# A change to a kernel

A Trainium2 kernel in raw Bass. Each change is traced through the code before it is run; then its result is given, and at the end why.

## The inputs

From the reference program:

~~~python
kernel_name = 'mk_gnn_preln_d2_gnn_r8_89a80f'
~~~

The reference program's inputs, by name, type and shape:

~~~text
x: float32 [6250, 64]
src: int32 [206250]
dst: int32 [206250]
edge_attr_64: float32 [206250, 64]
edge_weight: float32 [206250]
L0_gnn_W1: float32 [128, 64]
L0_gnn_b1: float32 [64]
L0_gnn_W2: float32 [64, 64]
L0_gnn_b2: float32 [64]
L0_gnn_U1: float32 [128, 64]
L0_gnn_c1: float32 [64]
L0_gnn_U2: float32 [64, 64]
L0_gnn_c2: float32 [64]
~~~

## The kernel

This version passes the check below. Parts that the changes do not touch are left out, as marked.

~~~python
from contextlib import ExitStack
import concourse.bass as bass
from concourse import mybir
ALU = mybir.AluOpType
ACT = mybir.ActivationFunctionType
F32 = mybir.dt.float32
I32 = mybir.dt.int32
AX_X = mybir.AxisListType.X
ds = bass.ds
P = 128
D = 64
T = 8
GE = P * T
W = 40
RING = 3
TWO = 2
NP = 125
BLK = 5
CN = NP * BLK
BC = BLK * D
WT = 6
FAR = -20000.0
ROUND = 12582912.0
SLACK = 31.0
STAGE = 4
HOTS = 8
AHEAD = 4
SPLIT = 3
PIECES = 10
SLOTS = 4
ALONE = 6
def steps(eng, count, unroll, body):
    assert count % unroll == 0
    for slot in range(unroll):
        body(slot, slot)
    with eng.Fori(1, count // unroll) as turn:
        for slot in range(unroll):
            body(turn * unroll + slot, slot)
def piped(eng, count, unroll, stages, between=None, alone=None):
    assert count % unroll == 0
    longest = max(lag for lag, _ in stages)
    alone = alone or -(-max(longest, 1) // unroll) * unroll
    def step(c, s):
        for lag, body in stages:
            if not isinstance(c, int) or 0 <= c - lag < count:
                body(c - lag, (s - lag) % unroll)
# ... lines 47 to 55 left out
def unrolled(count, stages, at, between):
    for c in range(count + max(lag for lag, _ in stages)):
        if c == at:
            between()
        for lag, body in stages:
            if 0 <= c - lag < count:
                body(c - lag, (c - lag) % 2)
# ... lines 63 to 66 left out
    def step(c, s):
        for lag, body in stages:
            if not isinstance(c, int) or 0 <= c - lag < count:
                body(c - lag, (s - lag) % unroll)
# ... lines 71 to 77 left out
def wait_step(eng, sem, g, each=1):
    if not isinstance(g, int) or g >= 0:
        eng.wait_ge(sem, (g + 1) * each)
def wait_count(eng, sem, n):
    if n > 0:
        eng.wait_ge(sem, n)
def build(nc, x, src, dst, edge_attr, edge_weight, w1, b1, w2, b2, u1, c1, u2, c2, out):
    N = x.shape[0]
    E = src.shape[0]
    NB = N // NP
    CHUNKS = NB // BLK
    FULL = E // GE
    GROUPS = FULL + 1
    OVERLAP = FULL * GE - (E - GE)
    HALF = (GROUPS // 2 + 1, GROUPS // 2 - 1)
    BATCHES = GROUPS // 2
    TILES = GROUPS * T
    COLS = 2 * T * WT
    GC = T * WT
    ROW = NB * GC
    KEYS = NB * WT
    PARAMETERS = 9
    WINDOWS = -(-N // W)
    assert GROUPS % 2 == 0 and HALF[0] % 2 == 0 and max(HALF) <= P and KEYS <= 512
    assert N == NB * NP and NB == CHUNKS * BLK and CHUNKS % 2 == 0 and FULL % RING == 0
    per_group = N * GE / E
    SUMMED = [min(GROUPS, -int(-(CN * (c + 1) + SLACK) // per_group) + 1) for c in range(CHUNKS)]
    READY = [SUMMED[c] + 6 for c in range(CHUNKS)]
    def ready_for(b):
        return sum(READY[c] <= 2 * b + 2 for c in range(CHUNKS - 1))
    def direct_upto(b):
        return sum(ready_for(i) > 0 for i in range(b + 1))
    def pieces(b):
        low = ready_for(b)
        first = [(low, low + 1)] if low % 2 else []
        return first + [(c, c + 2) for c in range(low + low % 2, CHUNKS, 2)]
    FIRST_PIECE = [sum(len(pieces(i)) for i in range(b)) for b in range(BATCHES + 1)]
    LAST_BATCH = [(SUMMED[c] - 1) // 2 for c in range(CHUNKS)]
    table1 = nc.dram_tensor("table1", (N, D), F32, kind="Internal").ap()
    table2 = nc.dram_tensor("table2", (N, D), F32, kind="Internal").ap()
    adjacency = [nc.dram_tensor(f"adjacency{h}", (HALF[h], P, ROW), F32, kind="Internal").ap() for h in range(2)]
    partial = nc.dram_tensor("partial", (BATCHES, P, COLS), F32, kind="Internal").ap()
    with ExitStack() as ctx:
        def sb(name, shape, dt=F32):
            return ctx.enter_context(nc.sbuf_tensor(name, shape, dt))
        def psum(name, shape):
            return ctx.enter_context(nc.psum_tensor(name, shape, F32))
        def sem(name):
            return ctx.enter_context(nc.semaphore(name))
        x_all = sb("x_all", [NP, NB * D])
        h2 = sb("h2", [NP, NB * D])
        cent = h2[:, :]
        row_all = h2[:, :]
        row_sum = sb("row_sum", [NP, NB])
        mean = sb("mean", [NP, NB])
# ... lines 133 to 142 left out
        tiles = stage[:, 0:STAGE * ROW].rearrange("p (s h c) -> p s h c", s=STAGE, h=NB)
# ... lines 144 to 182 left out
        key_now = sb("key_now", [P, T])
        bld = sb("bld", [P, HOTS * (P + KEYS)])
        assert PIECES * 4 * BLK * GC <= STAGE * ROW
        hot_w = bld[:, 0:HOTS * P].rearrange("p (s e) -> p s e", s=HOTS)
        hot_key = bld[:, HOTS * P:].rearrange("p (s c) -> p s c", s=HOTS)
        s_back = bld[:, 0:SLOTS * COLS].rearrange("p (s c) -> p s c", s=SLOTS)
        u_side = bld[:, 512:512 + 2 * P].rearrange("p (s c) -> p s c", s=2)
        u_turn = bld[:, 768:768 + 2 * D].rearrange("p (s f) -> p s f", s=2)
        place_hot = bld[:, 896:896 + 4 * W].rearrange("p (s c) -> p s c", s=2)
        iota_key = sb("iota_key", [P, KEYS])
        s_stage = sb("s_stage", [P, 2, COLS])
        ident = sb("ident", [P, P])
        ones = sb("ones", [P, P])
        iota = sb("iota", [P, 2 * W])
        eps = sb("eps", [P, 1])
        w1a = sb("w1a", [D + 1, D])
        w1b2 = sb("w1b2", [P, P])
        w2b = sb("w2b", [D + 1, D])
        w2bT = sb("w2bT", [D, D + 1])
        w2u = sb("w2u", [D + 1, D])
        u1a = sb("u1a", [D + 1, D])
        u1b = sb("u1b", [D, D])
        u2_s = sb("u2_s", [D + 1, D])
        twice = sb("twice", [P, D])
        pair = [psum(f"pair{i}", [P, 2, 512]) for i in range(4)]
        ea_bank = pair[0][:, 0, :]
        q_bank = pair[0][:, 1, :]
        sum_bank = pair[1][:, 0, :]
        mid_bank = pair[1][:, 1, :]
        build_bank = [pair[2][:, 0, :], pair[2][:, 1, :], pair[3][:, 0, :]]
        u_bank = [pair[3][:, 1, 0:COLS], pair[3][:, 0, 0:COLS]]
        turn_bank = pair[2][:, 0, 0:D]
        add_bank = pair[2][0:D, 1, 0:2 * W]
        def wide(slot):
            return pair[slot][0:D, :, :].rearrange("f b n -> f (b n)")[:, 0:BLK * P].rearrange(
                "f (b n) -> f b n", n=P)
        def tall(slot):
            return pair[2][0:NP, slot, 0:BC]
        x_loaded = [sem(f"x_loaded{c}") for c in range(CHUNKS)]
        w1_loaded = sem("w1_loaded")
        src_loaded = sem("src_loaded")
        dst_loaded = sem("dst_loaded")
# ... lines 225 to 284 left out
        acc_added = sem("acc_added")
# ... lines 286 to 288 left out
        tile_kept = sem("tile_kept")
        adj_stored = [sem(f"adj_stored{s}") for s in range(STAGE)]
        direct_done = sem("direct_done")
        direct_kept = sem("direct_kept")
        s_stored = [sem(f"s_stored{s}") for s in range(2)]
        g_made = sem("g_made")
        g_staged = sem("g_staged")
        up_made = sem("up_made")
        x1_made = sem("x1_made")
# ... lines 298 to 320 left out
        def blocks(dram, c):
            return dram[ds(c * CN, CN), :].rearrange("(b p) f -> p b f", p=NP)
        def chunked(t, c):
            return t[:, ds(c * BC, BC)]
        def by_block(ap):
            return ap.rearrange("p (b f) -> p b f", f=D)
        def of_chunk(ap, c):
            return ap[:, ds(c * BLK, BLK)]
        def spread(ap, n):
            return ap.rearrange("p (b o) -> p b o", o=1).to_broadcast([ap.shape[0], ap.shape[1], n])
        def edge_row(place):
            return E - GE if isinstance(place, int) and place == 0 else (place - 1) * GE
        def first_of(h):
            return h * HALF[0]
        def gathered_wait(eng, g, slot, before):
            turns = -(-(before - slot) // RING) if before else 0
            if isinstance(g, int):
                eng.wait_ge(gathered[slot], (g // RING + 1 + turns) * 16 * T)
            else:
                eng.wait_ge(gathered[slot], ((g - slot) // RING + 1 + turns) * 16 * T)
        def kept_group(g):
            return (adjacency[0], g) if g < HALF[0] else (adjacency[1], g - HALF[0])
        def half_of(bank, i):
            return bank[i % 2 * D:(i % 2 + 1) * D, :]
        def load_x(eng, c):
            eng.dma_start(by_block(chunked(x_all, c)), blocks(x, c)).then_inc(x_loaded[c], 16)
        def load_groups(eng, tile, dram, loaded):
            split = (HALF[0] - 1) * GE
            for h, g0, n, start in ((0, 1, HALF[0] - 1, 0), (1, 0, HALF[1], split)):
                many = n // 16 * 16
                of = dram[start:start + n * GE].rearrange("(g e) -> g e", e=GE)
                eng.dma_start(tile[g0:g0 + many, h, :], of[0:many, :]).then_inc(loaded, 16)
                eng.dma_start(tile[g0 + many:g0 + n, h, :], of[many:n, :]).then_inc(loaded, 16)
            eng.dma_start(tile[0:1, 0, :], dram[E - GE:E].rearrange("(o e) -> o e", o=1)).then_inc(loaded, 16)
        block = ctx.enter_context(nc.Block())
        @block.sync
        def _(sp):
            for c in range(CHUNKS):
                load_x(sp, c)
            def load_ea(g, slot):
                wait_step(sp, ea_turned, g - TWO)
                rows_of = edge_attr[ds(edge_row(g), GE), :].rearrange("(t p) f -> p t f", p=P)
                sp.dma_start(ea_ring[:, slot, :].rearrange("p (t f) -> p t f", f=D),
                             rows_of).then_inc(ea_loaded[slot], 16)
            def store_t1(c, slot):
                wait_step(sp, t1_staged, c)
                sp.dma_start(blocks(table1, c), by_block(chunked(row_all, c))).then_inc(t1_stored[slot], 16)
# ... lines 368 to 371 left out
            def store_adjacency(g):
                skip = ready_for(g // 2) * BLK * GC
                sp.wait_ge(tile_kept, (g + 1) * T)
                dram, at = kept_group(g)
                sp.dma_start(dram[at, :, skip:ROW], stage[:, g % STAGE * ROW + skip:(g % STAGE + 1) * ROW]
                             ).then_inc(adj_stored[g % STAGE], 16)
            def store_partial(b):
                n = direct_upto(b)
                sp.wait_ge(direct_kept, n)
                sp.dma_start(partial[b, :, :], s_stage[:, n % 2, :]).then_inc(s_stored[n % 2], 16)
            def load_partial(b):
                n = direct_upto(b) - 1
                if n >= SLOTS:
                    sp.wait_ge(piece_used, FIRST_PIECE[b - SLOTS + 1])
                sp.dma_start(s_back[:, n % SLOTS, :], partial[b, :, :]).then_inc(s_loaded[n % SLOTS], 16)
            def load_piece(b, n, low, high):
                slot = n % PIECES
                if n >= PIECES:
                    sp.wait_ge(piece_used, n - PIECES + 1)
                width = (high - low) * BLK * GC
                dram, at = kept_group(2 * b)
                sp.dma_start(piece[:, slot, 0:2 * width].rearrange("p (g w) -> p g w", g=2),
                             dram[at:at + 2, :, low * BLK * GC:high * BLK * GC].rearrange("g p w -> p g w")).then_inc(piece_loaded[slot], 16)
            def store_out(c, slot):
                wait_step(sp, out_staged, c)
                sp.dma_start(blocks(out, c), by_block(chunked(x_all, c))).then_inc(out_stored[slot], 16)
            def fast_groups():
                for g in range(SLOTS):
                    load_ea(g, g % TWO)
                for s in range(GROUPS + 4):
                    if 1 <= s <= GROUPS:
                        store_adjacency(s - 1)
                    if s % 2 == 0 and s >= 4:
                        b = s // 2 - 2
                        if b < BATCHES and ready_for(b):
                            store_partial(b)
                    if SLOTS <= s + 4 < GROUPS:
                        load_ea(s + 4, s % TWO)
            def fast_end():
                sp.wait_ge(direct_kept, direct_upto(BATCHES - 1))
                for s in range(STAGE):
                    sp.wait_ge(adj_stored[s], 16 * len(range(s, GROUPS, STAGE)))
                for s in range(2):
                    n = direct_upto(BATCHES - 1)
# ... lines 416 to 427 left out
            def store_t2(c, slot):
                wait_step(sp, h2_staged, c)
                sp.dma_start(blocks(table2, c), by_block(chunked(row_all, c))).then_inc(t2_stored[slot], 16)
# ... lines 431 to 445 left out
        def _(pool):
# ... lines 447 to 453 left out
            pool.iota(iota[:, :], [[1, 2 * W]], base=0, channel_multiplier=0,
                      allow_small_or_imprecise_dtypes=True).then_inc(consts_set, 1)
            pool.memset(bad[:, :], 0.0).then_inc(consts_set, 1)
            pool.memset(t_stage[:, :, :], 1.0).then_inc(consts_set, 1)
# ... lines 458 to 469 left out
            pool.iota(least[:, :], [[HALF[0], 2]], base=-1, channel_multiplier=1,
                      allow_small_or_imprecise_dtypes=True).then_inc(consts_set, 1)
            pool.memset(t_cols[:, :, :], FAR).then_inc(consts_set, 1)
            pool.iota(col_off[:, :, :], [[W, 2], [0, T], [1, WT]], base=0, channel_multiplier=0,
                      allow_small_or_imprecise_dtypes=True).then_inc(consts_set, 1)
            pool.wait_ge(consts_set, 13)
            pool.memset(hT[D:D + 1, :], 1.0).then_inc(ones_set, 1)
# ... lines 477 to 479 left out
            pool.iota(iota_key[:, :], [[1, KEYS]], base=0, channel_multiplier=0,
                      allow_small_or_imprecise_dtypes=True).then_inc(iotas_set, 1)
            pool.wait_ge(src_loaded, 80)
            for h in range(2):
# ... lines 484 to 498 left out
            def gather(table, g, slot):
                for t in range(T):
                    pool.indirect_dma_start(
                        out=rows[:, slot, t, :], out_offset=None, in_=table,
                        in_offset=bass.IndirectOffsetOnAxis(ap=idx[:, g, t:t + 1], axis=0),
                    ).then_inc(gathered[slot], 16)
            def gather1(g):
                if g >= RING:
                    pool.wait_ge(pre_made, g - RING + 1)
                gather(table1, g, g % RING)
            def gather2(g):
                if g >= RING:
                    pool.wait_ge(group_done, GROUPS + g - RING + 1)
                gather(table2, g, g % RING)
# ... lines 513 to 531 left out
        def _(act):
            def square(n):
                def body(c, slot):
                    wait_step(act, ln_cent, c + (n - 1) * CHUNKS)
                    act.activation(sq[:, slot, :], chunked(cent, c), ACT.Square).then_inc(ln_sq, 1)
                return body
            def root(n):
                def body(c, slot):
                    wait_step(act, ln_var, c + (n - 1) * CHUNKS)
                    act.activation(of_chunk(std, c), of_chunk(var, c), ACT.Sqrt, bias=eps[0:NP, :],
                                   scale=1.0 / D).then_inc(ln_std, 1)
                return body
# ... lines 544 to 548 left out
            def stage_hT(c, slot):
                wait_step(act, h_turned, c)
                act.copy(hT[0:D, ds(c * CN, CN)].rearrange("f (b n) -> f b n", n=NP),
                         wide(slot)[:, :, 0:NP]).then_inc(hT_staged, 1)
            def stage_t1(c, slot):
                wait_step(act, t1_made, c)
                act.copy(chunked(row_all, c), tall(slot)).then_inc(t1_staged, 1)
            def keep(j, to):
                h, q = j // 2 % 2, j % 2
                g0, n = first_of(h), HALF[h]
                act.wait_ge(table_turned, j + 1)
                act.copy(to[:, g0:g0 + n, 4 * q:4 * q + 4],
                         pair[3][:, j % 2, :].rearrange("p (t g) -> p g t", g=P)[:, 0:n, :]).then_inc(kept_act, 1)
            def keep_sources():
                for j in range(4):
                    keep(j, idx)
# ... lines 565 to 570 left out
            for h in range(2):
                last = act.copy(base_row[:, first_of(h):first_of(h) + HALF[h]],
                                pair[3][0:1, 1, h * P:h * P + HALF[h]])
            last.then_inc(base_made, 1)
            for h in range(2):
# ... lines 576 to 578 left out
                for o in range(2):
                    last = act.copy(node_off[o * D:(o + 1) * D, b0:b0 + n], turned[o * D:(o + 1) * D, :, o])
            last.then_inc(cols_kept, 1)
            def keep_eaT(g, slot, bank):
                wait_step(act, ea_turned, g)
                wait_step(act, q_made, g - TWO)
                act.copy(eaT[:, slot, :, :].rearrange("p a e -> p (a e)"), bank).then_inc(eaT_kept, 1)
            def make_hid(g, slot):
                wait_step(act, pre_made, g)
                wait_step(act, group_done, g - TWO)
                act.activation(hid[:, slot, :, 0:D], pre[:, slot, :, :], ACT.Relu).then_inc(hid_made, 1)
            def keep_tile(g, t):
                i = g * T + t
                if t == 0 and g >= STAGE:
                    act.wait_ge(adj_stored[g % STAGE], 16 * (g // STAGE))
                    wait_count(act, direct_done, direct_upto((g - STAGE) // 2))
                act.wait_ge(tile_built, i + 1)
                act.copy(tiles[:, g % STAGE, :, t * WT:(t + 1) * WT],
                         build_bank[i % 3][:, 0:KEYS].rearrange("p (h w) -> p h w", w=WT)).then_inc(tile_kept, 1)
            def keep_partial(b):
                n = direct_upto(b)
                act.wait_ge(direct_done, n)
                if n > 2:
                    act.wait_ge(s_stored[n % 2], 16 * ((n - 1) // 2))
                act.copy(s_stage[:, n % 2, :], u_bank[0]).then_inc(direct_kept, 1)
            def relu_g(c, half):
                cols = (0, SPLIT * NP) if half == 0 else (SPLIT * NP, CN)
                act.wait_ge(g_made, 2 * c + half + 1)
                wait_count(act, up_made, c)
                act.activation(t_stage[0:D, 0, cols[0]:cols[1]], mid_bank[0:D, 0:cols[1] - cols[0]],
                               ACT.Relu).then_inc(g_staged, 1)
            def clear_sums(c):
                last = N + W if c == CHUNKS - 1 else (c + 1) * CN
                act.wait_ge(g_made, 2 * c + 2)
                act.activation(acc2[:, c * CN:last], ones[0:D, 0:1].to_broadcast([D, last - c * CN]), ACT.Copy,
                               scale=0.0).then_inc(acc2_cleared, 1)
            def fast_groups():
                act.wait_ge(table_turned, 20)
                keep_eaT(0, 0, ea_bank)
                keep_eaT(1, 1, ea_bank)
                for s in range(GROUPS + 6):
                    if s < GROUPS:
                        for t in range(3):
                            keep_tile(s, t)
                        make_hid(s, s % TWO)
                        for t in range(3, T):
                            keep_tile(s, t)
                        if s + 2 < GROUPS:
                            keep_eaT(s + 2, s % TWO, ea_bank)
                    if s % 2 == 1 and s >= 3:
                        b = (s - 3) // 2
                        if b < BATCHES and ready_for(b):
                            keep_partial(b)
                    for c in range(CHUNKS):
                        if s == SUMMED[c]:
                            relu_g(c, 0)
                        if s == SUMMED[c] + 1:
                            relu_g(c, 1)
                        if s == SUMMED[c] + 2:
                            clear_sums(c)
                        if s == SUMMED[c] + 3:
                            square(2)(c, 0)
                        if s == SUMMED[c] + 4:
                            root(2)(c, 0)
            def keep_u(b):
                act.wait_ge(piece_used, FIRST_PIECE[b + 1])
                if b == 0:
                    act.wait_ge(pads_cleared, 1)
                wait_count(act, u_turned, b - 1)
                act.copy(u_side[:, b % 2, :].rearrange("p (g c) -> p g c", g=2)[:, :, 0:GC],
                         u_bank[b % 2].rearrange("p (g c) -> p g c", g=2)).then_inc(u_kept, 1)
            def keep_turned(b):
                act.wait_ge(u_turned, b + 1)
                wait_count(act, f_made, b - 1)
                act.copy(u_turn[:, b % 2, :], turn_bank).then_inc(u_turn_kept, 1)
            def fast_end():
                for i in range(BATCHES + 1):
                    if i < BATCHES:
                        keep_u(i)
                    if i >= 1:
                        keep_turned(i - 1)
            def stage_g(c, slot):
                wait_step(act, g_made, c)
                wait_step(act, up_made, c - 2)
                act.activation(t_stage[0:D, slot, :].rearrange("f (b n) -> f b n", n=NP),
                               wide(slot)[:, :, 0:NP], ACT.Relu).then_inc(g_staged, 1)
            def stage_a(c, slot):
                wait_step(act, a_turned, c - 2)
                act.copy(t_stage[0:D, slot, :], acc2[:, ds(c * CN, CN)]).then_inc(a_staged, 1)
            def slow_eaT(g, slot):
                keep_eaT(g, slot, pair[slot][:, 0, :])
# ... lines 670 to 685 left out
        def _(pe):
            def hold():
                pe.sem_inc(pe_held, 1)
            pe.wait_ge(consts_set, 6)
            def turn_half(j):
                h, q = j // 2 % 2, j % 2
                n = HALF[h]
                of = (src_f, lo_g, wgt_g, key_g, rel_g)[j // 4]
                for t in range(4 * q, 4 * q + 4):
                    last = pe.transpose(pair[3][:, j % 2, (t % 4) * P:(t % 4) * P + n],
                                        of[0:n, h, t * P:(t + 1) * P], ident[0:n, 0:n])
                last.then_inc(table_turned, 1)
            def turn_sources():
                for j in range(4):
                    pe.wait_ge(src_made, j // 2 + 1)
                    if j >= 2:
                        pe.wait_ge(kept_act, j - 1)
                    turn_half(j)
            def turn_h(c, slot):
                wait_step(pe, h_staged, c)
                wait_step(pe, hT_staged, c - 2)
                hold()
                for b in range(BLK):
                    last = pe.transpose(wide(slot)[:, b, 0:NP], h_stage[:, slot, b * D:(b + 1) * D],
                                        ident[0:NP, 0:NP])
                last.then_inc(h_turned, 1)
            def make_t1(c, slot):
                wait_step(pe, hT_staged, c)
                wait_step(pe, t1_staged, c - 2)
                if c == 0:
                    pe.wait_ge(w1_loaded, 32)
                    pe.wait_ge(ones_set, 1)
                for b in range(BLK):
                    n0 = c * CN + b * NP
                    last = pe.matmul(tall(slot)[:, b * D:(b + 1) * D], hT[:, n0:n0 + NP], w1a[:, :],
                                     start=True, stop=True)
                last.then_inc(t1_made, 1)
# ... lines 723 to 733 left out
            pe.wait_ge(w2_kept, 1)
            pe.matmul(pair[3][0:D + 1, 1, 0:D], w2bT[:, :], u1b[:, :], start=True, stop=True).then_inc(w2u_made, 1)
            pe.wait_ge(w2u_kept, 1)
            pe.wait_ge(bad_made, 3)
            pe.matmul(pair[3][:, 0, 0:2 * T + 2], ones[:, :], bad[:, :], start=True, stop=True).then_inc(bad_summed, 1)
            pe.wait_ge(cols_made, 1)
            pe.wait_ge(t1_staged, CHUNKS)
# ... lines 741 to 762 left out
            def turn_ea(g, slot, bank):
                pe.wait_ge(ea_loaded[slot], g // TWO * 16 + 16) if isinstance(g, int) else \
                    pe.wait_ge(ea_loaded[slot], (g - slot) // TWO * 16 + 16)
                for a in range(T // 2):
                    last = pe.transpose(bank[:, a * P:(a + 1) * P],
                                        ea_ring[:, slot, a * P:(a + 1) * P], ident[:, :])
                last.then_inc(ea_turned, 1)
            def make_q(g, slot, bank):
                wait_step(pe, eaT_kept, g)
                for a in range(T // 2):
                    last = pe.matmul(bank[:, a * P:(a + 1) * P], eaT[:, slot, a, :], w1b2[:, :],
                                     start=True, stop=True)
                last.then_inc(q_made, 1)
            def segment(out, lhs, slot, hot_slot, m):
                for t in range(T):
                    last = pe.matmul(out[0:m, 0:W], lhs[:, slot, t, 0:m], hot[:, hot_slot, t, :],
                                     start=(t == 0), stop=(t == T - 1))
                return last
            def sum_hid(g, slot):
                wait_step(pe, hot_made, g)
                wait_step(pe, hid_made, g)
                wait_step(pe, acc_added, g - 1)
                segment(sum_bank, hid, slot, slot, D + 1).then_inc(group_done, 1)
            def build_tile(g, t):
                i = g * T + t
                pe.wait_ge(tile_hot, i + 1)
                wait_count(pe, tile_kept, i - 2)
                pe.matmul(build_bank[i % 3][:, 0:KEYS], hot_w[:, i % HOTS, :], hot_key[:, i % HOTS, :], start=True,
                          stop=True).then_inc(tile_built, 1)
            def direct(b, half):
                many = ready_for(b) * BLK
                low, high = (0, many // 2) if half == 0 else (many // 2, many)
                if half == 0:
                    pe.wait_ge(tile_kept, (2 * b + 2) * T)
                    pe.wait_ge(h2_staged, ready_for(b))
                    wait_count(pe, direct_kept, direct_upto(b) - 1)
                slot = 2 * b % STAGE
                for h in range(low, high):
                    last = pe.matmul(half_of(u_bank[0], h), h2[:, h * D:(h + 1) * D], tiles[0:NP, slot:slot + 2, h, :],
                                     start=(h < 2), stop=(h >= many - 2))
                if half == 1:
                    last.then_inc(direct_done, 1)
            def make_g(c, half):
                cols = (0, SPLIT * NP) if half == 0 else (SPLIT * NP, CN)
                if half == 0:
                    pe.wait_ge(acc_added, SUMMED[c])
                    wait_count(pe, x1_made, c)
                else:
                    pe.wait_ge(g_staged, 2 * c + 1)
                for w, of in ((u1a, hT), (w2u, acc1)):
                    last = pe.matmul(mid_bank[0:D, 0:cols[1] - cols[0]], w[:, :],
                                     of[:, c * CN + cols[0]:c * CN + cols[1]], start=(w is u1a), stop=(w is w2u))
                last.then_inc(g_made, 1)
            def make_up(c):
                pe.wait_ge(g_staged, 2 * c + 2)
                for b in range(BLK):
                    last = pe.matmul(mid_bank[0:NP, b * D:(b + 1) * D], t_stage[:, 0, b * NP:(b + 1) * NP],
                                     u2_s[:, :], start=True, stop=True)
                last.then_inc(up_made, 1)
            def fast_groups():
                turn_ea(0, 0, ea_bank)
                pe.wait_ge(eaT_kept, 1)
                turn_ea(1, 1, ea_bank)
                make_q(0, 0, q_bank)
                for s in range(GROUPS + 6):
                    if s < GROUPS:
                        for t in range(3):
                            build_tile(s, t)
                        if s + 1 < GROUPS:
                            pe.wait_ge(pre_made, s + 1)
                            make_q(s + 1, (s + 1) % TWO, q_bank)
                        for t in range(3, 5):
                            build_tile(s, t)
                        sum_hid(s, s % TWO)
                        for t in range(5, T):
                            build_tile(s, t)
                        if s + 2 < GROUPS:
                            pe.wait_ge(eaT_kept, s + 2)
                            turn_ea(s + 2, s % TWO, ea_bank)
                    b = s // 2 - 1
                    if 0 <= b < BATCHES and ready_for(b):
                        direct(b, s % 2)
                    for c in range(CHUNKS):
                        if s == SUMMED[c]:
                            make_g(c, 0)
                        if s == SUMMED[c] + 1:
                            make_g(c, 1)
                        if s == SUMMED[c] + 2:
                            make_up(c)
            def multiply(b):
                bank = u_bank[b % 2]
                wait_count(pe, u_kept, b - 1)
                begun = ready_for(b) > 0
                if begun:
                    n = direct_upto(b) - 1
                    pe.wait_ge(s_loaded[n % SLOTS], 16 * (n // SLOTS + 1))
                    pe.matmul(bank, ident[:, :], s_back[:, n % SLOTS, :], start=True, stop=False)
                for i, (low, high) in enumerate(pieces(b)):
                    n = FIRST_PIECE[b] + i
                    slot = n % PIECES
                    pe.wait_ge(piece_loaded[slot], 16 * (n // PIECES + 1))
                    if b == 0 and high == CHUNKS:
                        pe.wait_ge(h2_staged, CHUNKS)
                    width = (high - low) * BLK * GC
                    held = piece[0:NP, slot, 0:2 * width].rearrange("p (g h c) -> p g h c", g=2, c=GC)
                    for h in range(low * BLK, high * BLK):
                        last = pe.matmul(half_of(bank, h), h2[:, h * D:(h + 1) * D], held[:, :, h - low * BLK, :],
                                         start=(not begun and h < 2), stop=(h >= NB - 2))
                    last.then_inc(piece_used, 1)
            def turn_u(b):
                pe.wait_ge(u_kept, b + 1)
                wait_count(pe, u_turn_kept, b)
                pe.matmul(turn_bank, u_side[:, b % 2, :], twice[:, :], start=True, stop=True).then_inc(u_turned, 1)
            def put(b):
                pe.wait_ge(u_turn_kept, b + 1)
                pe.wait_ge(place_made, b + 1)
                wait_count(pe, acc2_added, 2 * b)
                pe.matmul(add_bank, u_turn[:, b % 2, :], place_hot[:, b % 2, :], start=True,
                          stop=True).then_inc(f_made, 1)
            def turn_sums(c):
                pe.wait_ge(acc2_added, 2 * (LAST_BATCH[c] + 1))
                wait_count(pe, out_staged, c)
                for b in range(BLK):
                    n0 = c * CN + b * NP
                    last = pe.transpose(mid_bank[0:NP, b * D:(b + 1) * D], acc2[:, n0:n0 + NP], ident[0:D, 0:D])
                last.then_inc(a_turned, 1)
            def fast_end():
                pe.wait_ge(twice_made, 1)
                pe.wait_ge(direct_kept, direct_upto(BATCHES - 1))
                for i in range(BATCHES + 4):
                    if i < BATCHES:
# ... lines 894 to 901 left out
            def slow_turn(g, slot):
                wait_step(pe, eaT_kept, g - TWO)
                turn_ea(g, slot, pair[slot][:, 0, :])
            def slow_q(g, slot):
                wait_step(pe, pre_made, g - TWO)
                make_q(g, slot, pair[slot][:, 1, :])
            def windows(product, made, g_made, g_done):
                hold()
                with pe.Fori(0, WINDOWS) as k:
                    pe.wait_ge(made, g_made * WINDOWS + k + 1)
                    product().then_inc(wseg_made, 1)
                    pe.wait_ge(wacc_added, g_done * WINDOWS + k + 1)
                pe.nop().then_inc(group_done, 1)
            def slow1(g, slot):
                wait_step(pe, hid_made, g)
                windows(lambda: segment(pair[3][:, 0, :], hid, slot, 0, D + 1), whot_made, g, g)
            def slow2(g, slot):
                gathered_wait(pe, g, slot, GROUPS)
                windows(lambda: segment(pair[3][:, 0, :], rows, slot, 0, D), whot_weighed, g, g + GROUPS)
            def slow_g(c, slot):
                wait_step(pe, g_staged, c - 2)
                for b0, nb in ((0, 4), (4, 1)):
                    for w, of in ((u1a, hT), (w2u, acc1)):
                        last = pe.matmul(wide(slot)[:, b0:b0 + nb, 0:NP], w[:, :],
                                         of[:, ds(c * CN + b0 * NP, nb * NP)].rearrange("f (b n) -> f b n", n=NP),
                                         start=(w is u1a), stop=(w is w2u))
                last.then_inc(g_made, 1)
            def slow_up(c, slot):
                wait_step(pe, g_staged, c)
                wait_step(pe, x1_made, c - 2)
                for b in range(BLK):
                    last = pe.matmul(tall(slot)[:, b * D:(b + 1) * D], t_stage[:, slot, b * NP:(b + 1) * NP],
                                     u2_s[:, :], start=True, stop=True)
                last.then_inc(up_made, 1)
            def slow_out(c, slot):
                wait_step(pe, a_staged, c)
                wait_step(pe, out_staged, c - 2)
                hold()
                for b in range(BLK):
                    last = pe.transpose(tall(slot)[:, b * D:(b + 1) * D], t_stage[0:D, slot, b * NP:(b + 1) * NP],
                                        ident[0:D, 0:D])
                last.then_inc(a_turned, 1)
# ... lines 944 to 954 left out
        def _(dve):
            def centre(n):
                def body(c, slot):
                    k = c + (n - 1) * CHUNKS
                    dve.tensor_reduce(of_chunk(row_sum, c), by_block(chunked(x_all, c)), AX_X,
                                      ALU.add).then_inc(ln_sum, 1)
                    wait_step(dve, ln_sum, k)
                    dve.tensor_scalar(of_chunk(mean, c), of_chunk(row_sum, c), 1.0 / D, None,
                                      ALU.mult).then_inc(ln_mean, 1)
                    wait_step(dve, ln_mean, k)
                    dve.tensor_tensor(by_block(chunked(cent, c)), by_block(chunked(x_all, c)),
                                      spread(of_chunk(mean, c), D), ALU.subtract).then_inc(ln_cent, 1)
                return body
            def variance(n):
                def body(c, slot):
                    wait_step(dve, ln_sq, c + (n - 1) * CHUNKS)
                    dve.tensor_reduce(of_chunk(var, c), by_block(sq[:, slot, :]), AX_X, ALU.add).then_inc(ln_var, 1)
                return body
            def normalise(n, c, to, staged):
                k = c + (n - 1) * CHUNKS
                wait_step(dve, ln_std, k)
                dve.reciprocal(of_chunk(rstd, c), of_chunk(std, c)).then_inc(ln_rstd, 1)
                wait_step(dve, ln_rstd, k)
                dve.scalar_tensor_tensor(out=by_block(to), in0=by_block(chunked(cent, c)), scalar=0.0,
                                         in1=spread(of_chunk(rstd, c), D), op0=ALU.max,
                                         op1=ALU.mult).then_inc(staged, 1)
            def stage_h(c, slot):
                wait_step(dve, h_turned, c - 2)
                normalise(1, c, h_stage[:, slot, :], h_staged)
            def centre_x(c, slot):
                dve.wait_ge(x_loaded[c], 16)
                centre(1)(c, slot)
            unrolled(CHUNKS, ((1, variance(1)), (0, centre_x), (1, stage_h)), 0, lambda: None)
            def tiled(ap):
                return ap.rearrange("g (t e) -> g t e", t=T)
# ... lines 990 to 1000 left out
            for h in range(2):
                n = HALF[h]
                dve.wait_ge(t_rel_made, h + 1)
                dve.tensor_reduce(t_max[0:n, h, :], tiled(key_g[0:n, h, :]), AX_X, ALU.max).then_inc(t_range_made, 1)
                dve.tensor_reduce(t_min[0:n, h, :], tiled(key_g[0:n, h, :]), AX_X, ALU.min).then_inc(t_range_made, 1)
            dve.wait_ge(base_begun, 2)
            for h in range(2):
# ... lines 1008 to 1043 left out
            for h in range(2):
                n = HALF[h]
                dve.wait_ge(hi_made, 5 + h)
                dve.scalar_tensor_tensor(out=key_g[0:n, h, :], in0=hi_g[0:n, h, :], scalar=float(WT),
                                         in1=key_g[0:n, h, :], op0=ALU.mult, op1=ALU.add
                                         ).then_inc(key_masked if h else key_made, 1)
                if h == 0:
                    dve.wait_ge(key_made, 1)
# ... lines 1052 to 1065 left out
            for h in range(2):
                n = HALF[h]
                dve.tensor_scalar(rel_g[0:n, h, :], dst_i[0:n, h, :], base[0:n, h:h + 1], None,
                                  ALU.subtract).then_inc(rel_masked if h else rel_made, 1)
                if h == 0:
                    dve.wait_ge(rel_made, 1)
                    dve.memset(rel_g[0:1, 0, 0:OVERLAP], FAR).then_inc(rel_masked, 1)
            def keep(j, to):
                h, q = j // 2 % 2, j % 2
                g0, n = first_of(h), HALF[h]
                dve.wait_ge(table_turned, j + 1)
                dve.tensor_copy(to[:, g0:g0 + n, 4 * q:4 * q + 4],
                                pair[3][:, j % 2, :].rearrange("p (t g) -> p g t", g=P)[:, 0:n, :]).then_inc(kept_dve, 1)
# ... lines 1079 to 1089 left out
            def over_window(ap):
                return ap.rearrange("p (t o) -> p t o", o=1).to_broadcast([P, T, W])
            def at_group(table, g):
                return table[:, g, :] if isinstance(g, int) else table[:, ds(g, 1), :].rearrange("p o t -> p (o t)")
            def add_product(g, place, bank):
                slot = place % TWO
                gathered_wait(dve, g, place % RING, 0)
                wait_step(dve, q_made, g)
                wait_step(dve, hid_made, g - TWO)
                dve.tensor_tensor(pre[:, slot, :, :], rows[:, place % RING, :, :],
                                  bank.rearrange("p (t f) -> p t f", f=D), ALU.add).then_inc(pre_made, 1)
            def make_hot(g):
                wait_step(dve, group_done, g - TWO)
                dve.tensor_tensor(hot[:, g % TWO, :, :], iota_bc, over_window(rel[:, g, :]),
                                  ALU.is_equal).then_inc(hot_made, 1)
            def add_sums(g):
                start = dve.value_load(base_row[0:1, g:g + 1], min_val=0, max_val=N)
                to = acc1[:, ds(start, W)]
                wait_step(dve, group_done, g)
                wait_step(dve, acc_added, g - 1)
                dve.tensor_tensor(to, to, sum_bank[0:D + 1, 0:W], ALU.add).then_inc(acc_added, 1)
            def make_tile(i):
                g, t = i // T, i % T
                wait_count(dve, tile_built, i - HOTS + 1)
                dve.tensor_scalar(hot_w[:, i % HOTS, :], iota_key[:, 0:P], lo[:, g, t:t + 1], wgt[:, g, t:t + 1],
                                  ALU.is_equal, ALU.mult)
                dve.tensor_scalar(hot_key[:, i % HOTS, :], iota_key[:, :], key[:, g, t:t + 1], None,
                                  ALU.is_equal).then_inc(tile_hot, 1)
            def add_up(c, up):
                wait_step(dve, up_made, c)
                dve.tensor_tensor(chunked(x_all, c), chunked(x_all, c), up, ALU.add).then_inc(x1_made, 1)
                wait_step(dve, x1_made, c)
            def stage_h2(c, slot):
                normalise(2, c, chunked(row_all, c), h2_staged)
            def fast_groups():
                for i in range(AHEAD):
                    make_tile(i)
                for s in range(GROUPS + 6):
                    if s < GROUPS:
                        add_product(s, s, q_bank)
                        make_hot(s)
                    if 1 <= s <= GROUPS:
                        add_sums(s - 1)
                    for i in range(s * T + AHEAD, (s + 1) * T + AHEAD):
                        if i < TILES:
                            make_tile(i)
                    for c in range(CHUNKS):
                        if s == SUMMED[c] + 3:
                            add_up(c, mid_bank[0:NP, 0:BC])
                            centre(2)(c, 0)
                        if s == SUMMED[c] + 4:
                            variance(2)(c, 0)
                        if s == SUMMED[c] + 5:
                            stage_h2(c, 0)
            def put(b):
                for o in range(2):
                    start = dve.value_load(base_row[0:1, 2 * b + o:2 * b + o + 1], min_val=0, max_val=N)
                    to = acc2[:, ds(start, W)]
                    if o == 0:
                        dve.wait_ge(f_made, b + 1)
                    wait_count(dve, acc2_added, 2 * b + o)
                    dve.tensor_tensor(to, to, add_bank[:, o * W:(o + 1) * W], ALU.add).then_inc(acc2_added, 1)
            def fast_end():
                dve.wait_ge(tile_built, TILES)
                dve.memset(bld[:, 512:512 + 2 * P], 0.0).then_inc(pads_cleared, 1)
                dve.wait_ge(acc2_cleared, CHUNKS)
                for i in range(BATCHES + 4):
                    if i < BATCHES:
                        wait_count(dve, f_made, i - 1)
                        dve.tensor_scalar(place_hot[:, i % 2, :], iota[:, :], node_off[:, i:i + 1], None,
                                          ALU.is_equal).then_inc(place_made, 1)
                    if 2 <= i <= BATCHES + 1:
                        put(i - 2)
                    for c in range(CHUNKS):
                        if i == LAST_BATCH[c] + 3:
                            dve.wait_ge(a_turned, c + 1)
                            dve.tensor_tensor(chunked(x_all, c), chunked(x_all, c), mid_bank[0:NP, 0:BC],
                                              ALU.add).then_inc(out_staged, 1)
            def windows(acc, m, g, done, weigh):
# ... lines 1169 to 1185 left out
            def slow1(g, place):
                add_product(g, place, pair[place % TWO][:, 1, :])
                windows(acc1, D + 1, g, 0, False)
                dve.wait_ge(group_done, g + 1)
            def slow2(g, slot):
                windows(acc2, D, g, GROUPS, True)
                dve.wait_ge(group_done, g + 1 + GROUPS)
            def slow_up(c, slot):
                add_up(c, tall(slot))
            def slow_out(c, slot):
                wait_step(dve, a_turned, c)
                dve.tensor_tensor(chunked(x_all, c), chunked(x_all, c), tall(slot),
                                  ALU.add).then_inc(out_staged, 1)
# ... lines 1199 to 1210 left out
_INS = ['x', 'src', 'dst', 'edge_attr_64', 'edge_weight', 'L0_gnn_W1', 'L0_gnn_b1', 'L0_gnn_W2', 'L0_gnn_b2',
        'L0_gnn_U1', 'L0_gnn_c1', 'L0_gnn_U2', 'L0_gnn_c2']
def kernel(**inputs):
# ... lines 1214 to 1219 left out
    for name in _INS:
        a = _np.ascontiguousarray(inputs[name])
        arrays[f"in_{name}_dram"] = a
        args.append(nc.dram_tensor(f"in_{name}_dram", a.shape, _mybir.dt.from_np(a.dtype), kind="ExternalInput").ap())
    shape = _np.asarray(inputs['x']).shape
    args.append(nc.dram_tensor("out_0_dram", shape, _mybir.dt.float32, kind="ExternalOutput").ap())
# ... lines 1226 to 1229 left out
~~~

## The check

Each version is built for the chip and then run in the instruction-level simulator with its race detector on. The run must end, and the outputs must be finite and agree with the reference within bounds. A version can fail by a data race, a semaphore race, a deadlock, NaN or inf, wrong values, a read of memory that it has not written, or a refusal by the build. The simulator fills memory that was never written with NaN and refuses most reads of bytes that still belong to an earlier tile.

## Change 1, to the kernel above

~~~diff
--- before.py
+++ after.py
@@ -23,8 +23,8 @@
 ROUND = 12582912.0
 SLACK = 31.0
 STAGE = 4
-HOTS = 8
-AHEAD = 4
+HOTS = 12
+AHEAD = 8
 SPLIT = 3
 PIECES = 10
 SLOTS = 4
@@ -207,9 +207,13 @@
         pair = [psum(f"pair{i}", [P, 2, 512]) for i in range(4)]
         ea_bank = pair[0][:, 0, :]
         q_bank = pair[0][:, 1, :]
-        sum_bank = pair[1][:, 0, :]
-        mid_bank = pair[1][:, 1, :]
-        build_bank = [pair[2][:, 0, :], pair[2][:, 1, :], pair[3][:, 0, :]]
+        MID = SPLIT * NP + 1
+        assert MID + W + COLS <= 512
+        mid_bank = pair[1][:, 1, 0:MID]
+        sum_bank = pair[1][:, 1, MID:MID + W]
+        direct_bank = pair[1][:, 1, MID + W:MID + W + COLS]
+        build_bank = [pair[1][:, 0, :], pair[2][:, 0, :], pair[2][:, 1, :], pair[3][:, 0, :], pair[3][:, 1, :]]
+        BUILDS = len(build_bank)
         u_bank = [pair[3][:, 1, 0:COLS], pair[3][:, 0, 0:COLS]]
         turn_bank = pair[2][:, 0, 0:D]
         add_bank = pair[2][0:D, 1, 0:2 * W]
@@ -594,13 +598,13 @@
                     wait_count(act, direct_done, direct_upto((g - STAGE) // 2))
                 act.wait_ge(tile_built, i + 1)
                 act.copy(tiles[:, g % STAGE, :, t * WT:(t + 1) * WT],
-                         build_bank[i % 3][:, 0:KEYS].rearrange("p (h w) -> p h w", w=WT)).then_inc(tile_kept, 1)
+                         build_bank[i % BUILDS][:, 0:KEYS].rearrange("p (h w) -> p h w", w=WT)).then_inc(tile_kept, 1)
             def keep_partial(b):
                 n = direct_upto(b)
                 act.wait_ge(direct_done, n)
                 if n > 2:
                     act.wait_ge(s_stored[n % 2], 16 * ((n - 1) // 2))
-                act.copy(s_stage[:, n % 2, :], u_bank[0]).then_inc(direct_kept, 1)
+                act.copy(s_stage[:, n % 2, :], direct_bank).then_inc(direct_kept, 1)
             def relu_g(c, half):
                 cols = (0, SPLIT * NP) if half == 0 else (SPLIT * NP, CN)
                 act.wait_ge(g_made, 2 * c + half + 1)
@@ -786,8 +790,8 @@
             def build_tile(g, t):
                 i = g * T + t
                 pe.wait_ge(tile_hot, i + 1)
-                wait_count(pe, tile_kept, i - 2)
-                pe.matmul(build_bank[i % 3][:, 0:KEYS], hot_w[:, i % HOTS, :], hot_key[:, i % HOTS, :], start=True,
+                wait_count(pe, tile_kept, i - BUILDS + 1)
+                pe.matmul(build_bank[i % BUILDS][:, 0:KEYS], hot_w[:, i % HOTS, :], hot_key[:, i % HOTS, :], start=True,
                           stop=True).then_inc(tile_built, 1)
             def direct(b, half):
                 many = ready_for(b) * BLK
@@ -798,7 +802,7 @@
                     wait_count(pe, direct_kept, direct_upto(b) - 1)
                 slot = 2 * b % STAGE
                 for h in range(low, high):
-                    last = pe.matmul(half_of(u_bank[0], h), h2[:, h * D:(h + 1) * D], tiles[0:NP, slot:slot + 2, h, :],
+                    last = pe.matmul(half_of(direct_bank, h), h2[:, h * D:(h + 1) * D], tiles[0:NP, slot:slot + 2, h, :],
                                      start=(h < 2), stop=(h >= many - 2))
                 if half == 1:
                     last.then_inc(direct_done, 1)
~~~

### Trace

1. The diff, in order.
- `HOTS` 8→12, `AHEAD` 4→8: sizes `bld`, the `hot_w`/`hot_key` slots, and the DVE lead in `make_tile`.
- Banks: `mid_bank`, `sum_bank` and new `direct_bank` become column ranges of `pair[1][:, 1]`. `build_bank` grows from 3 to 5 entries, adding `pair[1][:, 0]` and `pair[3][:, 1]`. `BUILDS` = 5.
- `keep_tile`: reads `build_bank[i % BUILDS]`.
- `keep_partial`: reads `direct_bank` instead of `u_bank[0]`.
- `build_tile`: waits `tile_kept` ≥ i-4 and writes `build_bank[i % BUILDS]`.
- `direct`: accumulates into `direct_bank`.

2. Column arithmetic. MID = 3*125+1 = 376, W = 40, COLS = 2*8*6 = 96, so 376+40+96 = 512 and the assert holds. `make_g` half 0 uses 375 columns, half 1 uses 250, and `make_up` and `turn_sums` use 5*64 = 320, all below 376. `mid_bank[0:NP, 0:BC]` also fits. No bytes overlap among the three ranges, and each matmul stays in one bank.

3. Hot slots. `make_tile(i)` waits `tile_built` ≥ i-11, so slot i%12 is free because tile i-12 has been built. The first waiting tile is i=12, which needs tile 0. At DVE step s the last tile made is 8s+15, needing `tile_built` ≥ 8s+4, that is tile (s, t=3). PE reaches it after `make_q(s+1)`, which needs `pre_made` ≥ s+1, incremented by `add_product(s)` earlier in the same DVE step. `sum_hid(s)`, two builds later, needs `acc_added` ≥ s, supplied by `add_sums(s-1)`, also before those tiles. In the last step `if i < TILES` cuts the list. No cycle.

4. Build banks. Tile i reuses the bank of tile i-5; `wait_count(pe, tile_kept, i - BUILDS + 1)` asks for i-4 copies, which is tile i-5 kept. At i=4 there is no wait, at i=5 one copy, at i=100 ninety-six. PE and ACT use the same modulus, so these reads and writes are ordered.

5. Does the new use of `pair[3][:, 1]` meet setup readers? Tile 4 needs `tile_hot` ≥ 5, after the DVE `keep` copies in that queue. PE waits `eaT_kept` ≥ 1 in `fast_groups`, and ACT increments it after its `base_row` and `node_off` copies; the Trainium skill's PSUM page calls the ScalarE and VectorE queues strict FIFO. At the tail, PE waits `direct_kept` for `direct_upto(BATCHES - 1)`, and the last `keep_partial` follows every `keep_tile` on ACT, so `u_bank[0]` is free before `multiply(0)`. That place closes.

6. `bld` space. It grows by 4*(128+KEYS)*4 bytes per partition; with KEYS ≤ 512 that is at most 10,240. Many tiles are in left-out lines, so the total cannot be formed. The later views of `bld` end at 896+160 = 1056 elements, inside the larger tile.

7. Written-bits in the shared bank. `direct(b, 0)` runs at s = 2b+2 with `start=(h < 2)`, `direct(b, 1)` at s = 2b+3 with no start. Between them PE runs `sum_hid(2b+3)` while 2b+3 < GROUPS. Its first matmul is `start=(t == 0)` on `out[0:65, 0:W]`, now in the same 2 KiB bank. Per the Trainium skill's PSUM page, `first_mm` clears the bits of the whole bank over the quadrants written: 65 partitions round up to 0..95.

8. Consequence of step 7. The first even-h matmul of half 1 (partitions 0..63) finds its `direct_bank` bits clear and overwrites half 0's sum. The first odd-h matmul does so on partitions 64..95; partitions 96..127 still add. Example: `ready_for(b)` = 1 gives many = 5 with halves (0,2) and (2,5), so h=0 is lost entirely and h=1 on 64..95. `make_g(c, 0)` and `make_up(c)`, also with `start=True`, fall between halves too when SUMMED[c] is even, and `make_g(c, 1)` when it is odd. Formerly `u_bank[0]` had its own bank, and nothing else started a group there. On a chip the truncated partial is stored, reloaded through `s_back` and reaches `out`: wrong, finite values.

9. Is the shared bank ordered across engines? `add_sums(g)` on DVE reads `sum_bank` after `group_done` ≥ g+1. PE meanwhile goes on past `sum_hid(g)` through builds 5..7 and `turn_ea` to `direct(b, g % 2)`. `direct` waits only `tile_kept`, `h2_staged` and `direct_kept` in half 0, and nothing in half 1. On PE, `acc_added` is waited on only by `sum_hid(g+1)` and by `make_g(c, 0)`, whose wait for SUMMED[c] covers reads up to group SUMMED[c]-1, not the current one. So the DVE read of columns 376..415 and the PE write of columns 416..511 have no order, in one bank and the same quadrants.

10. More such pairs. `relu_g(c, 0)` on ACT reads `mid_bank` after `g_made` while PE proceeds to `sum_hid(s+1)`, which waits `hot_made`, `hid_made` and `acc_added` only. ACT does make `hid_made` for s+1 after `relu_g` of step s, so that write is ordered. But `make_g(c, 0)` at s = SUMMED[c] itself writes while `add_sums(s)` may read: with only `acc_added` ≥ s needed, nothing holds it. `keep_partial(b)` on ACT comes at the end of step 2b+3, and `sum_hid(2b+4)` needs `hid_made` of the next ACT step, so that pair is ordered. `add_up` on DVE reads `mid_bank` at step SUMMED+3 after `add_sums`, while PE may be in `direct` of the same step; unordered again.

11. Does disjointness of columns save step 9? The Trainium skill's PSUM page says a TensorE write against a VectorE read in one bank × quadrant collides even on disjoint columns. The old layout gave each of these purposes its own bank; the new one takes that separation away and adds no wait.

12. Weighing. Slot rotation, bank rotation and deadlock checks close. Two faults remain, both in `pair[1][:, 1]`. The lost accumulation is certain on every schedule. The unordered PE write against the DVE read of the same bank recurs over every started batch, and a race detector that counts bank conflicts would meet it during the run, before outputs are compared. If bank conflicts with disjoint bytes are not reported, the lost accumulation is what remains. The forecast is a PSUM bank race first, with wrong values as the close alternative.

Verdict before the run: it fails with a data race (chance of passing: 3 in 100).

### Result

The version failed with a data race.

~~~text
PsumBankConflict: PSUM bank conflict (core 0): DVE READ(pair1) and the earlier Activation READ(pair1) both use PSUM bank 3, partitions 0-31, and nothing orders them: the earlier instruction is Activation instruction #317 and engine DVE is only synchronized with Activation instructions through #310.
Prior Instruction I-12890 : ACT Activation wait:S[g_made]>=1 out=[dt.float32@t_stage_set:[[1250, 64], [1, 375]]] in=[dt.float32@pair1_set+512:[[1024, 64], [1, 375]], 0, 1, 0] func=ActivationFunctionType.Relu  update:S[g_staged]++1
Current Instruction I-36962 : DVE TensorTensor out=[dt.float32@nodes_set:R[DVE_tmp_36967][[12540, 65], [1, 40]]] in=[dt.float32@nodes_set:R[DVE_tmp_36967][[12540, 65], [1, 40]], dt.float32@pair1_set+888:[[1024, 65], [1, 40]]] op=AluOpType.add  update:S[acc_added]++1
~~~

## Trying a fix

Step 10 found the missing order between `make_g(c, 0)` and `add_sums(s)`. In the message `relu_g(0, 0)`, ACT #317 at offset 512, and `add_sums`, DVE at 888 = 512 + 376, both read bank 3, while DVE knows ACT only through #310. Step 7's open group needs closing too.

~~~diff
--- before.py
+++ after.py
@@ -824,4 +824,9 @@
                                      u2_s[:, :], start=True, stop=True)
                 last.then_inc(up_made, 1)
+            def settle(s, sums, b):
+                wait_count(pe, acc_added, sums)
+                wait_count(pe, g_staged, sum((SUMMED[c] < s) + (SUMMED[c] + 1 < s) for c in range(CHUNKS)))
+                wait_count(pe, x1_made, sum(SUMMED[c] + 2 < s for c in range(CHUNKS)))
+                wait_count(pe, direct_kept, direct_upto(min(b, BATCHES - 1)))
             def fast_groups():
                 turn_ea(0, 0, ea_bank)
@@ -838,4 +843,5 @@
                         for t in range(3, 5):
                             build_tile(s, t)
+                        settle(s, s, s // 2 - 2)
                         sum_hid(s, s % TWO)
                         for t in range(5, T):
@@ -845,6 +851,10 @@
                             turn_ea(s + 2, s % TWO, ea_bank)
                     b = s // 2 - 1
-                    if 0 <= b < BATCHES and ready_for(b):
-                        direct(b, s % 2)
+                    if s % 2 and 0 <= b < BATCHES and ready_for(b):
+                        settle(s, min(s + 1, GROUPS), b - 1)
+                        direct(b, 0)
+                        direct(b, 1)
+                    if any(0 <= s - SUMMED[c] <= 2 for c in range(CHUNKS)):
+                        settle(s, min(s + 1, GROUPS), (s - 3) // 2)
                     for c in range(CHUNKS):
                         if s == SUMMED[c]:
~~~

Before each use of the shared bank, PE now waits for every earlier ACT and DVE read there, so later readers inherit that order. The two `direct` halves run back to back, so no start flag cuts their sum. The risk is deadlock: `add_up` at DVE step s needs 8s+4 built tiles, and PE has issued 8s+5 before `sum_hid(s)`; `add_sums(s)` needs only PE work already issued. All five build banks stay, and a pass is likely. Chance of passing: 85 in 100.

The patched version passed the check.

The pass confirms that the new waits end in no deadlock; the patched version was not run on a chip. It cures the fault and keeps all five build banks. It gives up PE running ahead of `add_sums(s)` and `add_up`, and half 0 of `direct` in the even step. "Before each use" is too wide: `turn_sums` has no `settle` and rests on its own waits and those of `fast_end`. No hunk was tested alone.

## Why change 1 failed

Step 10 checked `relu_g` only against PE. The group that `add_sums` reads there is `SUMMED[0]`: `make_g(0, 0)` waits for `acc_added` ≥ `SUMMED[0]`, which covers groups up to `SUMMED[0]` - 1, while PE has already run `sum_hid(SUMMED[0])`. A later group is ordered, since its `hid_made` comes after this `relu_g` on ACT. For this group, the `hid_made` behind `group_done` was incremented before `relu_g`, and `add_sums` waits on nothing else from ACT.

The rule is in the message and in the Trainium skill's page PSUM — Partial Sum Buffer: two engines must not use one bank and quadrant at once, reads against reads and disjoint columns included. Before the change, `sum_bank` and `mid_bank` had a bank each.

On a chip. The same PSUM page measured a ScalarE read together with a VectorE read raising `PSUM_COLLISION`, with mostly wrong data.

The trace in hindsight. The forecast of a PSUM bank race was right, but the pair was not reached. Steps 9 to 11 found the shared bank and the missing order; step 10 came nearest with `make_g(c, 0)` against `add_sums(s)`, yet missed ACT against DVE.

Step 12 is false in counting only two faults: the ACT read against the DVE read is another. It is also false in expecting the run to meet the PE write against the DVE read that recurs "over every started batch". The run stopped before that, on two reads; `direct` needs 2b+2 ≥ `SUMMED[0]` + 6, later than `relu_g(0, 0)`.

The result settles that disjoint columns are reported. The lost sums of steps 7 and 8 follow from the PSUM page, but no run showed them. The patched version closes that gap: `direct(b, 0)` and `direct(b, 1)` run back to back, with no other group's start between them. Step 5 rested partly on left-out setup lines.

To carry over. When PSUM tiles are packed into one bank, list every pair of accesses by different engines that share a 32-partition quadrant of that bank, reads against reads included, and find the wait that orders each pair. Also check whether another group's `start=True` falls inside an accumulation left open in the same quadrants of that bank.
